# Graph layer: weighted neighbour means, then two attention layers with normalisation

A Trainium2 kernel in raw Bass, and a series of changes to it. Each change is traced through the code, then its result is given.

The kernel sorts 53125 edges into 464 chunks of 128 and handles them in quads of `QUAD` = 4 chunks, with four quads to a turn. Pool gathers node rows from DRAM tables by indirect DMA. In `attend`, ScalarE builds one-hot blocks in `oh`, the PE transposes them into PSUM bank 0 or 1, ScalarE copies them to `ohT`, and the PE multiplies `ohT` with the source scores into bank 2 or 3. VectorE adds the gathered scores, ScalarE takes the exponential, VectorE weights the messages (in layer "2" the one-hots), the PE sums them per group of two chunks in banks 4 to 7, and VectorE adds the sums to `work`. Counting semaphores such as `ohT_psum`, `ohT_ready`, `ssrc_ready` and `sum_free` order each hand-over, and most buffers have two halves used in turn.

## The inputs

The reference program's inputs, by name, type and shape:

~~~text
x: float32 [3125, 256]
src: int32 [53125]
dst: int32 [53125]
edge_weight: float32 [53125]
L1_gnn_W_heads: float32 [8, 64, 256]
L1_gnn_b_heads: float32 [8, 64]
L1_gnn_a_heads: float32 [8, 128]
L1_gnn_g_heads: float32 [8, 64]
L1_gnn_beta_heads: float32 [8, 64]
L1_gnn_W_out: float32 [256, 512]
L1_gnn_b_out: float32 [256]
L1_gnn_a_out: float32 [512]
L1_gnn_g_out: float32 [256]
L1_gnn_beta_out: float32 [256]
~~~

## The kernel

This version passes the check below. Parts that the changes do not touch are left out, as marked.

~~~python
import concourse.bass as bass
from concourse import mybir
from contextlib import ExitStack
F32 = mybir.dt.float32
I32 = mybir.dt.int32
BF16 = mybir.dt.bfloat16
FP16 = mybir.dt.float16
U16 = mybir.dt.uint16
ALU = mybir.AluOpType
ACT = mybir.ActivationFunctionType
AX = mybir.AxisListType
P = 128
N = 3125
C = 256
HALF = C // 2
E = 53125
HEADS, D = 8, 64
HD = HEADS * D
T = -(-N // P)
LAST = N - (T - 1) * P
COLS = 420
FULL = E // COLS
TAIL = E - FULL * COLS
GP = 2
GROUPS = (E + T * (GP * P - 1)) // (GP * P)
CHUNKS = GROUPS * GP
QUAD = 4
QUADS = CHUNKS // QUAD
UNROLL = 4
SLOTS = UNROLL * QUAD
TILE_AT = 4
ROUNDS = CHUNKS // SLOTS
W1 = HD + HEADS
W2 = C + 1
BATCH = 10
BATCHES = COLS // BATCH
CUT = (0, 14 * SLOTS, CHUNKS)
WIDEST = max(CUT[1], CHUNKS - CUT[1])
SPREAD = 52
RING = 2
FIELDS = 6 * P
SLOT_W = BATCH * (FIELDS + WIDEST) // 2
BLOCK = 5
EPS = 1e-5
ALPHA = 0.2
assert CHUNKS % SLOTS == 0 and CHUNKS <= 512 and P * COLS >= E and FULL < P and COLS % BATCH == 0
assert SLOT_W <= 12 * HD and T % BLOCK == 0 and all(c % 2 == 0 for c in CUT)
def build(nc, x, src, dst, edge_weight, W_heads, b_heads, a_heads, g_heads, beta_heads,
          W_out, b_out, a_out, g_out, beta_out, out):
    ctx = ExitStack()
    with ctx:
        def sb(name, shape, dt=F32):
            return ctx.enter_context(nc.sbuf_tensor(name, shape, dt))
        def sem(name):
            return ctx.enter_context(nc.semaphore(name))
        ctx.enter_context(nc.allow_non_contiguous_dma(reason="small weight vectors"))
        bank = [ctx.enter_context(nc.psum_tensor(f"bank{i}", [P, 512], F32)) for i in range(8)]
        turned = [bank[i][:, 0:QUAD * P // 2].bitcast(BF16) for i in range(2)]
        table_a = nc.dram_tensor("table_a", (T * P, HALF), F32, kind="Internal").ap()
        table_b = nc.dram_tensor("table_b", (T * P, HALF), F32, kind="Internal").ap()
        table_1 = nc.dram_tensor("table_1", (T * P, W1), F32, kind="Internal").ap()
        table_2 = nc.dram_tensor("table_2", (T * P, W2), F32, kind="Internal").ap()
        iota_f = sb("iota_f", [P, 512])
        iota_lane = sb("iota_lane", [P, P], BF16)
        iota_chunk = sb("iota_chunk", [P, CHUNKS], FP16)
        row_i = sb("row_i", [P, 1], I32)
        row_f = sb("row_f", [P, 1])
        ident = sb("ident", [P, P])
        ident_bf = sb("ident_bf", [P, P], BF16)
        before = sb("before", [P, P])
        ones = sb("ones", [P, COLS])
        eps = sb("eps", [P, 1])
        scratch = sb("scratch", [P, 12 * HD])
        def carve(at, a, b):
            return scratch[:, at:at + a * b].rearrange("p (a b) -> p a b", a=a)
        in_tile = scratch[:, 0:T * COLS // 2].bitcast(BF16).rearrange("p (t c) -> p t c", t=T)
        msg = carve(0, 2 * QUAD, HD)
        square = carve(0, 4, HD)
        neg_exp = carve(4 * HD, 2, HD)
        final = carve(6 * HD, 4, C)
        prep = scratch[:, T * COLS // 2:T * COLS // 2 + 2 * COLS].bitcast(I32)
        ohT = scratch[:, 8 * HD:9 * HD].bitcast(BF16).rearrange("p (a b) -> p a b", a=2)
        featT = carve(10 * HD, 2, HD)
        off_by = carve(10 * HD, 2 * QUAD, P)
        scratch2 = sb("scratch2", [P, 7 * COLS])
        def row_of(n, width=COLS):
            return scratch2[:, n * COLS:n * COLS + width]
        lo_i, tile_f, pos, pos_i = row_of(0).bitcast(I32), row_of(1), row_of(2), row_of(3).bitcast(I32)
        rank = row_of(4, 2 * COLS).rearrange("p (a c) -> p a c", a=2)
        mask_now = row_of(6).bitcast(BF16).rearrange("p (a c) -> p a c", a=2)
        s_odd, s_node = row_of(4, WIDEST), row_of(5, WIDEST)
# ... lines 92 to 96 left out
        xs = sb("xs", [P, T, C])
        work = sb("work", [P, T, HD])
        stats = sb("stats", [P, T, 6])
        mv = sb("mv", [P, T, 2])
        rstd = sb("rstd", [P, T])
        nbias = sb("nbias", [P, T])
        norm = work[:, :, 0:C]
        acc = {"S": work[:, :, C:C + HALF + 1], "D": work[:, :, 0:HALF + 1]}
        s_src1 = sb("s_src1", [P, T, HEADS])
        s_src2 = sb("s_src2", [P, T, 1])
        s_rest = [scratch[:, 9 * HD + i * T * HEADS:9 * HD + (i + 1) * T * HEADS].rearrange("p (t h) -> p t h", h=HEADS) for i in range(2)]
        given = sb("given", [P, 15, COLS])
        nat = {"src": given[:, 0, :].bitcast(I32), "dst": given[:, 1, :].bitcast(I32)}
        nat_w = given[:, 2, :]
        def pairs(row, dt):
            return given[:, row, :].bitcast(dt).rearrange("p (c two) -> p c two", two=2)
        bits = [prep[:, 0:COLS], prep[:, COLS:2 * COLS], given[:, 14, :].bitcast(I32)]
        w_part = [pairs(3 + f, BF16) for f in range(3)]
        lane = {"S": pairs(6, BF16), "D": pairs(10, BF16)}
        chunk = {"S": pairs(7, FP16), "D": pairs(11, FP16)}
# ... lines 117 to 128 left out
        def ring_field(slot, f, dt=BF16):
            a = (scratch if slot == 0 else sort_ring)[:, f * BATCH * P // 2:(f + 1) * BATCH * P // 2]
            return a.bitcast(dt).rearrange("p (j c) -> p j c", c=P)
# ... lines 132 to 144 left out
        def row_slots(a, n):
            return (rows_near if a < SLOTS // 2 else rows_far)[:, a % (SLOTS // 2):a % (SLOTS // 2) + n, :]
        oh = sb("oh", [P, SLOTS, P])
        oh_flat = oh[:, :, :].rearrange("p a c -> p (a c)")
        wh = oh_flat[:, 0:4 * C].rearrange("p (k c) -> p k c", c=C)
        wo = oh_flat[:, 4 * C:4 * C + 2 * HD].rearrange("p (k c) -> p k c", c=HD)
        score = sb("score", [P, 2, QUAD * HEADS])
        lrelu = sb("lrelu", [P, 2, QUAD * HEADS])
        e_att = sb("e_att", [P, 2, QUAD * HEADS])
        gains = sort_ring[:, 0:3 * (HD + C)]
        s_parts = sort_ring[:, 3 * (HD + C):3 * (HD + C) + 3 * T * HEADS // 2].bitcast(BF16).rearrange("p (f t h) -> p f t h", f=3, h=HEADS)
        gh, betah = gains[:, 0:HD], gains[:, HD:2 * HD]
        go, betao = gains[:, 2 * HD:2 * HD + C], gains[:, 2 * HD + C:2 * (HD + C)]
        bias = {"1": gains[:, 2 * (HD + C):2 * (HD + C) + HD], "2": gains[:, 2 * (HD + C) + HD:3 * (HD + C)]}
        whT = sb("whT", [P, 2, HD])
        ah = sb("ah", [P, 4 * 2 * HEADS])
        ahT = sb("ahT", [P, 2, 2 * HEADS])
        bh_col = sb("bh_col", [P, 4])
        bah = sb("bah", [1, 2 * HEADS])
        woT = sb("woT", [P, 4, C + 2])
        ao = sb("ao", [P, 4])
# ... lines 166 to 212 left out
        z_ready = {o: sem(f"z_ready_{o}") for o in "12"}
        lrelu_ready = {o: sem(f"lrelu_ready_{o}") for o in "12"}
        e_ready = {o: sem(f"e_ready_{o}") for o in "12"}
        msg_ready = {o: sem(f"msg_ready_{o}") for o in "12"}
        featT_psum = {o: sem(f"featT_psum_{o}") for o in "12"}
        featT_ready = {o: sem(f"featT_ready_{o}") for o in "12"}
        dense_psum = {o: sem(f"dense_psum_{o}") for o in "12"}
        dense_dve = {o: sem(f"dense_dve_{o}") for o in "12"}
        acc_cleared = sem("acc_cleared")
        s_split = sem("s_split")
        head_sum = sem("head_sum")
        centred = sem("centred")
        squared = sem("squared")
        square_used = sem("square_used")
        scaled = sem("scaled")
        gained = sem("gained")
        offset_added = sem("offset_added")
        exp_ready = sem("exp_ready")
        z_done = sem("z_done")
        final_ready = sem("final_ready")
        q_out = [sem(f"q_out{i}") for i in range(4)]
        def batch_after(step):
            return (step + 1) * BATCHES // SPREAD - 1 if step < SPREAD and (step + 1) * BATCHES // SPREAD > step * BATCHES // SPREAD else None
        def part_beside(phase, step):
            if phase == 0 and step >= CUT[1] // QUAD:
                return 2, "D", 0, batch_after(step - CUT[1] // QUAD)
            return (1, "S", 1, batch_after(step)) if phase == 0 else (3, "D", 1, batch_after(step))
        def tile_numbers(engine, o, at, n):
            return nc.values_load_multi_w_load_instructions(
                group_tile[o][0:1, bass.ds(at, n)], engines=[engine], min_val=0, max_val=T - 1,
                skip_runtime_bounds_check_because="clamped to T - 1 when made")[1]
        block = ctx.enter_context(nc.Block())
        @block.sync
        def _(sp):
# ... lines 247 to 274 left out
            for o, table, width, landed in (("1", table_1, W1, tab_1), ("2", table_2, W2, tab_2)):
                for t in range(T):
                    sp.wait_ge(dense_dve[o], t + 1)
                    sp.dma_start(table[t * P:(t + 1) * P, :], stage[:, t % 2, 0:width]).then_inc(landed[t % 2], 16)
            for t in range(T):
                n = P if t < T - 1 else LAST
# ... lines 281 to 285 left out
        def _(pool):
            nc.gpsimd.iota(iota_i[:, :], pattern=[[1, 512]], base=0, channel_multiplier=0).then_inc(iota_made, 1)
            nc.gpsimd.iota(row_i[:, :], pattern=[[0, 1]], base=0, channel_multiplier=1).then_inc(iota_made, 1)
            nc.gpsimd.memset(xs[:, T - 1, :], 0.0).then_inc(pad_row, 1)
            nc.gpsimd.memset(work[:, :, C:HD], 0.0).then_inc(acc_zeroed, 1)
            def gather(table, to, order, c):
                nc.gpsimd.indirect_dma_start(
                    out=to, out_offset=None, in_=table[:, :],
                    in_offset=bass.IndirectOffsetOnAxis(ap=s_idx[order][:, c:c + 1], axis=0),
                ).then_inc(gathered[c % SLOTS], 16)
            def gather_layer0(phase, order, table):
                for c in range(CHUNKS):
                    if c in CUT:
                        pool.wait_ge(edges_sorted, phase * 2 + CUT.index(c) + 1)
                    pool.wait_ge(chunks_summed, phase * CHUNKS + c + 1)
                    gather(table, rows0[:, c % SLOTS, 0:HALF], order, c)
            def gather_layer1(o, table, width):
                for c in range(CHUNKS):
                    if c >= SLOTS and o == "1":
# ... lines 305 to 309 left out
            def link(ins):
                linked[0] += 1
                ins.then_inc(pool_chain, 1)
                pool.wait_ge(pool_chain, linked[0])
            g = nc.gpsimd
            def both(a):
                return a.unsqueeze(2).to_broadcast([P, COLS, 2])
# ... lines 317 to 325 left out
            def index_fields(o, n):
                pool.wait_ge(bits_made, n)
                g.tensor_copy(half_index[o], both(bits[0]))
                link(g.tensor_tensor(bits[1], bits[1], bits[2], ALU.add))
                g.tensor_scalar(odd_and_lo[o], bits[1], 1.0, None, ALU.add).then_inc(fields_made, 1)
# ... lines 331 to 337 left out
            gather_layer0(1, "D", table_b)
            def clear(o, t, width):
                pool.wait_ge(featT_psum[o], t + 1)
                nc.gpsimd.memset(work[:, t, 0:width], 0.0).then_inc(acc_cleared, 1)
            for t in range(T):
                clear("1", t, HD)
# ... lines 344 to 347 left out
            for t in range(T):
                pool.wait_ge(head_sum, t + 1)
                y = work[:, t, :].rearrange("p (h d) -> p h d", h=HEADS)
                nc.gpsimd.tensor_tensor(y, y, head_mean[:, t, :].unsqueeze(2).to_broadcast([P, HEADS, D]), ALU.subtract).then_inc(centred, 1)
            LAG = 4
            for t in range(T + LAG):
# ... lines 354 to 365 left out
        def _(act):
            def place_fields(part, o, b):
                n = part * BATCHES + b
                act.wait_ge(lane_ready, n + 1)
                for j in range(BATCH):
                    c = b * BATCH + j
                    last = nc.scalar.activation(oh_i2[n % RING][:, j, :], oh_lane[n % RING][:, j, :], ACT.Copy,
                                                scale=odd_and_lo[o][:, c:c + 1])
                last.then_inc(fields_ready, 1)
            def scale_rows(o, phase, q):
                for k in range(QUAD):
                    c, slot = q * QUAD + k, (q * QUAD + k) % SLOTS
                    act.wait_ge(gathered[slot], 16 * (phase * ROUNDS + c // SLOTS + 1))
                    nc.scalar.activation(rows0[:, slot, 0:HALF], rows0[:, slot, 0:HALF], ACT.Copy,
                                         scale=s_w[o][:, c:c + 1]).then_inc(rows_scaled, 1)
            def normalise(t):
                nc.scalar.activation(norm[:, bass.ds(t, 1), :].rearrange("p t c -> p (t c)"), xs[:, bass.ds(t, 1), :].rearrange("p t c -> p (t c)"),
                                     ACT.Relu, bias=nbias[:, bass.ds(t, 1)], scale=rstd[:, bass.ds(t, 1)]).then_inc(normed, 1)
            act.wait_ge(pe_chain, 1)
            for m in range(2):
# ... lines 386 to 407 left out
            def evacuate_features(o, t, nk):
                act.wait_ge(featT_psum[o], t + 1)
                if t >= 2:
                    act.wait_ge(dense_psum[o], t - 1)
                nc.scalar.copy(featT[:, t % 2, 0:nk], bank[t % 2][:, 0:nk]).then_inc(featT_ready[o], 1)
# ... lines 413 to 423 left out
            def attend(o):
                heads = HEADS if o == "1" else 1
                def one_hots(q, u):
                    side = u % 2 * QUAD
                    if not isinstance(q, int) or q >= 2:
                        act.wait_ge(oh_ready[o], q - 1)
                    for k in range(QUAD):
                        last = nc.scalar.activation(off_by[:, side + k, :], iota_f[:, 0:P], ACT.Abs, scale=-1.0,
                                                    bias=s_lo["S"][:, bass.ds(q * QUAD + k, 1)])
                    last.then_inc(off_made[o], 1)
                    act.wait_ge(off_made[o], q + 1)
                    nc.scalar.activation(oh[:, u % UNROLL * QUAD:(u % UNROLL + 1) * QUAD, :], off_by[:, side:side + QUAD, :], ACT.Relu,
                                         scale=-1.0, bias=ones[:, 0:1]).then_inc(oh_ready[o], 1)
                def transposed(q, u):
                    act.wait_ge(ohT_psum[o], q + 1)
                    nc.scalar.activation(ohT[:, u % 2, :], turned[u % 2], ACT.Copy).then_inc(ohT_ready[o], 1)
                def weights(q, u):
                    act.wait_ge(lrelu_ready[o], q + 1)
                    nc.scalar.activation(e_att[:, u % 2, 0:QUAD * heads], lrelu[:, u % 2, 0:QUAD * heads], ACT.Exp,
                                         scale=-1.0).then_inc(e_ready[o], 1)
                def turn(i):
                    for u in range(UNROLL):
                        q = i * UNROLL + u
                        if not isinstance(i, int) or q + 1 < QUADS:
                            weights(i * UNROLL + (u + 1), u + 1)
                        if not isinstance(i, int) or q + 2 < QUADS:
                            transposed(i * UNROLL + (u + 2), u)
                        if not isinstance(i, int) or q + 3 < QUADS:
                            if not isinstance(i, int) or q >= 1:
                                act.wait_ge(sum_ready[o], i * (2 * UNROLL) + 2 * u)
                            one_hots(i * UNROLL + (u + 3), u + 3)
                act.wait_ge(dense_psum[o], T)
                for q in range(3):
                    one_hots(q, q)
                transposed(0, 0)
                transposed(1, 1)
                weights(0, 0)
                turn(0)
                for i in range(1, ROUNDS - 1):
                    turn(i)
                turn(ROUNDS - 1)
# ... lines 465 to 489 left out
            for t in range(T + 2):
                if t < T:
                    act.wait_ge(gained, T + t + 1)
                    nc.scalar.activation(work[:, t, 0:C], work[:, t, 0:C], ACT.Copy, scale=rstd[:, t:t + 1]).then_inc(scaled, 1)
                if t >= 2:
                    elu_exponential(T + t - 2, (T + t) % 2, work[:, t - 2, 0:C])
        @block.tensor
        def _(pe):
            def prefix(n):
                pe.wait_ge(counted, T * (n + 1))
                nc.tensor.matmul(bank[6][:, 0:T], before[:, :], count[:, :], start=True, stop=True)
                nc.tensor.matmul(bank[7][:, 0:T], ones[:, 0:P], count[:, :], start=True, stop=True).then_inc(offsets, 1)
                pe.wait_ge(tiles_found, n + 1)
                for j in range(2):
                    last = nc.tensor.matmul(bank[7][0:1, (2 + j) * P:(3 + j) * P], tile_of[:, j:j + 1], ident[:, :],
                                            start=True, stop=True)
                last.then_inc(tiles_in_row, 1)
            pe.wait_ge(consts_made, 1)
            prefix(0)
            pe.wait_ge(q_weights, 16 * 9)
            for k in range(4):
                for m in range(2):
# ... lines 512 to 527 left out
            for k in range(2):
                last = nc.tensor.matmul(bank[5][0:1, 16:18], bo_col[:, k:k + 1], ao[:, k:k + 3:2],
                                        start=(k == 0), stop=(k == 1))
            last.then_inc(pe_chain, 1)
            def place(part, h, b):
                n, at, to = part * BATCHES + b, CUT[h], CUT[h + 1]
                if b == 0 and part >= 2:
                    pe.wait_ge(edges_sorted, part - 1)
                pe.wait_ge(col_ready, n + 1)
                pe.wait_ge(fields_ready, n + 1)
                for j in range(BATCH):
                    start, stop = b == 0 and j == 0, b == BATCHES - 1 and j == BATCH - 1
# ... lines 540 to 543 left out
                    last = nc.tensor.matmul(bank[2][:, at:to], oh_i2[n % RING][:, j, :], chunks, start=start, stop=stop)
                last.then_inc(col_free, 1)
            def sum_rows(o, phase, q):
                pe.wait_ge(oh_ready[o], q + 1)
                for k in range(QUAD):
                    c = q * QUAD + k
                    g, slot = c // GP, c % SLOTS
                    if k % GP == 0:
                        pe.wait_ge(sum_free[o], g + 1)
                    pe.wait_ge(rows_scaled, phase * CHUNKS + c + 1)
                    nc.tensor.matmul(bank[4 + g % 4][:, 0:HALF + 1], oh[:, slot, :], rows0[:, slot, :],
                                     start=(k % GP == 0), stop=(k % GP == GP - 1)).then_inc(chunks_summed, 1)
            pe.wait_ge(w_evac, 1)
            for b in range(BATCHES):
                place(0, 0, b)
                if b == 14:
                    prefix(1)
            for o, phase in (("S", 0), ("D", 1)):
                for q in range(QUADS):
                    sum_rows(o, phase, q)
                    part, po, h, b = part_beside(phase, q)
                    if b is not None:
                        place(part, h, b)
            def dense(o, nk, width, rhs, rhs_s, b_s, ns, feats_ready, feat):
                for t in range(T + 1):
                    if t < T:
                        feats_ready(t)
                        if t >= 2:
                            pe.wait_ge(featT_ready[o], t - 1)
                        for k in range(nk):
                            last = nc.tensor.transpose(bank[t % 2][:, k * P:(k + 1) * P], feat[:, t, k * P:(k + 1) * P], ident[:, :])
                        last.then_inc(featT_psum[o], 1)
                    if t >= 1:
                        u = t - 1
                        pe.wait_ge(featT_ready[o], u + 1)
                        if u >= 2:
                            pe.wait_ge(dense_dve[o], u - 1)
                        for k in range(nk):
                            last = nc.tensor.matmul(bank[2 + u % 2][:, 0:width], featT[:, u % 2, k * P:(k + 1) * P], rhs[:, k, :],
                                                    start=(k == 0), stop=(k == nk - 1 and rhs_s is not None))
                        if rhs_s is None:
                            last = nc.tensor.matmul(bank[2 + u % 2][:, width - ns:width], ones[0:1, 0:P], b_s[0:1, :], start=False, stop=True)
                        else:
                            nc.tensor.matmul(bank[4 + u % 2][:, 0:ns], ones[0:1, 0:P], b_s[0:1, :], start=True, stop=False)
                            for k in range(nk):
                                last = nc.tensor.matmul(bank[4 + u % 2][:, 0:ns], featT[:, u % 2, k * P:(k + 1) * P], rhs_s[:, k, :],
                                                        start=False, stop=(k == nk - 1))
                        last.then_inc(dense_psum[o], 1)
            def attend(o):
                heads, width = (HEADS, HD) if o == "1" else (1, C)
                def transposed(q, u):
                    pe.wait_ge(oh_ready[o], q + 1)
                    for k in range(QUAD):
                        upper = oh[:, u % UNROLL * QUAD + k, :].bitcast(BF16)[:, 1:2 * P:2]
                        last = nc.tensor.transpose(turned[u % 2][:, k * P:(k + 1) * P], upper, ident_bf[:, :])
                    last.then_inc(ohT_psum[o], 1)
                def source_scores(q, u, tiles):
                    pe.wait_ge(ohT_ready[o], q + 1)
                    if q == 0:
                        pe.wait_ge(s_split, int(o))
                    for k in range(QUAD):
                        for f in range(3):
                            last = nc.tensor.matmul(bank[2 + u % 2][:, k * heads:(k + 1) * heads], ohT[:, u % 2, k * P:(k + 1) * P],
                                                    s_parts[:, f, bass.ds(tiles[k // 2], 1), 0:heads].rearrange("p t h -> p (t h)"),
                                                    start=(f == 0), stop=(f == 2))
                    last.then_inc(ssrc_ready[o], 1)
                def sums(q, u):
                    for k in range(QUAD):
                        if k % GP == 0:
                            pe.wait_ge(sum_free[o], q * 2 + (k // GP + 1))
                        pe.wait_ge(msg_ready[o], q * QUAD + (k + 1))
                        m = msg[:, u % 2 * QUAD + k, 0:width]
                        if o == "1":
                            lanes, rows = oh[:, u * QUAD + k, :], m
                        else:
                            lanes, rows = m[:, 0:P], row_slots(u * QUAD + k, 1)[:, 0, 0:width]
                        mm = nc.tensor.matmul(bank[4 + u % 2 * 2 + k // GP][:, 0:width], lanes, rows,
                                              start=(k % GP == 0), stop=(k % GP == GP - 1))
                        if k % GP == GP - 1:
                            mm.then_inc(sum_ready[o], 1)
                def turn(i):
                    n = 2 * UNROLL if not isinstance(i, int) or i < ROUNDS - 1 else 2 * UNROLL - 2
                    tiles = tile_numbers(mybir.EngineType.PE, "S", i * (2 * UNROLL) + (TILE_AT + 2), n)
                    for u in range(UNROLL):
                        q = i * UNROLL + u
                        if not isinstance(i, int) or q + 1 < QUADS:
                            source_scores(i * UNROLL + (u + 1), u + 1, tiles[2 * u:2 * u + 2])
                        if not isinstance(i, int) or q + 2 < QUADS:
                            transposed(i * UNROLL + (u + 2), u + 2)
                        sums(q, u)
                transposed(0, 0)
                transposed(1, 1)
                source_scores(0, 0, tile_numbers(mybir.EngineType.PE, "S", TILE_AT, 2))
                turn(0)
                for i in range(1, ROUNDS - 1):
                    turn(i)
                turn(ROUNDS - 1)
            dense("1", 2, HD, whT, ahT, bah, 2 * HEADS, lambda t: pe.wait_ge(normed, T + t + 1), norm)
            pe.wait_ge(dense_dve["1"], T)
            attend("1")
            dense("2", 4, C + 2, woT, None, bao, 2, lambda t: pe.wait_ge(z_done, t + 1), work)
            pe.wait_ge(dense_dve["2"], T)
            attend("2")
        @block.vector
        def _(dve):
            v = nc.vector
            linked = [0]
            def link(ins):
                linked[0] += 1
                ins.then_inc(dve_chain, 1)
                dve.wait_ge(dve_chain, linked[0])
# ... lines 655 to 663 left out
            dve.wait_ge(iota_made, 2)
            link(v.tensor_copy(iota_f[:, :], iota_i[:, :]))
            link(v.tensor_copy(row_f[:, :], row_i[:, :]))
            link(v.tensor_scalar(pad_at[:, :], row_f[:, :], float(-FULL), 0.0, ALU.add, ALU.max))
            link(v.tensor_scalar(pad_at[:, :], pad_at[:, :], float(COLS), float(P * CHUNKS + 1), ALU.mult, ALU.add))
            v.tensor_copy(group_no[:, 0:1], row_f[:, :])
            v.tensor_scalar(group_no[:, 1:2], row_f[:, :], float(P), None, ALU.add)
            v.tensor_copy(iota_lane[:, :], iota_i[:, 0:P])
            v.tensor_copy(iota_chunk[:, :], iota_i[:, 0:CHUNKS])
            v.tensor_scalar(ident[:, :], iota_f[:, 0:P], row_f[:, :], None, ALU.is_equal)
            v.tensor_scalar(ident_bf[:, :], iota_f[:, 0:P], row_f[:, :], None, ALU.is_equal)
            link(v.tensor_scalar(before[:, :], iota_f[:, 0:P], row_f[:, :], None, ALU.is_gt))
            dve.sem_inc(consts_made, 1)
            dve.sem_inc(chunks_summed, SLOTS)
            dve.sem_inc(col_free, RING)
            for o in "SD":
                dve.sem_inc(sum_free[o], 4)
            def tile_statistics(t):
                v.bn_stats(stats[:, bass.ds(t, 1), :].rearrange("p t c -> p (t c)"),
                           xs[:, bass.ds(t, 1), :].rearrange("p t c -> p (t c)")).then_inc(stats_ready, 1)
            def tile_moments(t, before):
                dve.wait_ge(stats_ready, t + (before + 1))
                v.bn_aggr(mv[:, t, :], stats[:, t, :]).then_inc(moments_ready, 1)
            def scales(n, a, b):
                dve.wait_ge(std_ready, n + 1)
                link(v.reciprocal(rstd[:, a:b], rstd[:, a:b]))
                v.scalar_tensor_tensor(out=nbias[:, a:b], in0=mv[:, a:b, 0], scalar=-1.0, in1=rstd[:, a:b],
                                       op0=ALU.mult, op1=ALU.mult).then_inc(nb_ready, 1)
            def at_t(a, t):
                return a[:, bass.ds(t, 1), :].rearrange("p t c -> p (t c)")
            def split_key(key):
                link(v.tensor_scalar(lo_i[:, :], key, 7, None, ALU.logical_shift_right))
                link(v.tensor_copy(tile_f[:, :], lo_i[:, :]))
            def index_bits(key, other):
                v.tensor_scalar(bits[0], other, 1, None, ALU.logical_shift_right)
                v.tensor_scalar(bits[1], other, 1, 7, ALU.bitwise_and, ALU.logical_shift_left)
                v.tensor_scalar(bits[2], key, P - 1, None, ALU.bitwise_and).then_inc(bits_made, 1)
            def count_tile(t, mask):
                v.tensor_scalar(mask, tile_f[:, :], float(t), 0.0, ALU.is_equal, ALU.add,
                                accum_out=count[:, t:t + 1]).then_inc(counted, 1)
# ... lines 704 to 710 left out
            def mask_tile(t):
                v.tensor_scalar(mask_now[:, t % 2, :], tile_f[:, :], float(t), None, ALU.is_equal).then_inc(masked, 1)
            def rank_tile_again(t, before):
                dve.wait_ge(masked, t + 1)
                return rank_tile(t, mask_now[:, t % 2, :], before, (lambda: mask_tile(t + 1)) if t + 1 < T else None)
            def first_positions(n):
# ... lines 717 to 730 left out
                link(v.tensor_scalar(pos[:, :], iota_f[:, 0:COLS], pad_at[:, :], None, ALU.add))
            def chunks_and_lanes(o, n, last):
                if last is not None:
                    link(last)
# ... lines 735 to 741 left out
                v.tensor_copy(group_tile[o][0:1, TILE_AT:], bank[7][0:1, 2 * P:2 * P + GROUPS])
            def place_batch(part, o, h, b):
                n, width = part * BATCHES + b, CUT[h + 1] - CUT[h]
                slot, cols = n % RING, slice(b * BATCH, (b + 1) * BATCH)
                def two(a):
                    return a.rearrange("p j (c two) -> p j c two", two=2)
                def along(a, w):
                    return a[:, cols, :].unsqueeze(2).to_broadcast([P, BATCH, w // 2, 2])
                def across(a, w):
                    return a.rearrange("p (c two) -> p c two", two=2).unsqueeze(1).to_broadcast([P, BATCH, w // 2, 2])
                dve.wait_ge(col_free, n + 1)
                v.tensor_tensor(two(oh_lane[slot]), across(iota_lane[:, :], P), along(lane[o], P), ALU.is_equal).then_inc(lane_ready, 1)
                v.tensor_tensor(two(oh_chunk[slot][:, :, 0:width]), across(iota_chunk[:, CUT[h]:CUT[h + 1]], width),
                                along(chunk[o], width), ALU.is_equal)
# ... lines 756 to 758 left out
                v.tensor_tensor(two(oh_i1[slot]), two(oh_lane[slot]), along(half_index[o], P), ALU.mult).then_inc(col_ready, 1)
            def merge(part, o, h):
                at, to = CUT[h], CUT[h + 1]
                odd, node = s_odd[:, 0:to - at], s_node[:, 0:to - at]
                dve.wait_ge(col_free, RING + (part + 1) * BATCHES)
                link(v.tensor_scalar(node, bank[2][:, at:to], -1.0, None, ALU.add))
                link(v.tensor_scalar(odd, node, float(P), None, ALU.is_ge))
# ... lines 766 to 769 left out
            def one_hots(o, phase, q):
                dve.wait_ge(chunks_summed, phase * CHUNKS + q * QUAD + QUAD)
                v.tensor_tensor(oh[:, q * QUAD % SLOTS:q * QUAD % SLOTS + QUAD, :],
                                iota_f[:, 0:P].unsqueeze(1).to_broadcast([P, QUAD, P]),
                                s_lo[o][:, q * QUAD:(q + 1) * QUAD].unsqueeze(2).to_broadcast([P, QUAD, P]),
                                ALU.is_equal).then_inc(oh_ready[o], 1)
            def add_group(o, acc, tile, g, psum, banks):
                dve.wait_ge(sum_free[o], g + banks)
                a = acc[:, bass.ds(tile, 1), :].rearrange("p t c -> p (t c)")
                v.tensor_add(a, a, psum).then_inc(sum_free[o], 1)
            def add_sums(o, phase, q, tiles):
                for j in range(2):
                    g = q * 2 + j
                    dve.wait_ge(chunks_summed, SLOTS + phase * CHUNKS + GP * (g + 1))
                    add_group(o, acc[o], tiles[j], g, bank[4 + g % 4][:, 0:HALF + 1], 4)
# ... lines 785 to 801 left out
            def degrees(o):
                link(v.tensor_scalar(rdeg[:, :, :], acc[o][:, :, HALF:HALF + 1], 1.0, None, ALU.max))
                link(v.reciprocal(rdeg[:, :, :], rdeg[:, :, :]))
            def add_means(o, half, a, b):
                mean = acc[o][:, a:b, 0:HALF]
                link(v.tensor_tensor(mean, mean, rdeg[:, a:b, :].to_broadcast([P, b - a, HALF]), ALU.mult))
                link(v.tensor_tensor(half[:, a:b, :], half[:, a:b, :], mean, ALU.add))
# ... lines 809 to 846 left out
            def means_between(q):
                if q == 56:
                    degrees("S")
                if q >= 60 and q % 4 == 0 and (q - 60) // 4 < T // BLOCK:
                    t = (q - 60) // 4 * BLOCK
                    add_means("S", xs[:, :, 0:HALF], t, t + BLOCK)
            layer0("D", 1, means_between)
            degrees("D")
            def dense(o, width, ns, s_src, landed, t):
                dve.wait_ge(dense_psum[o], t + 1)
                if t >= 2:
                    dve.wait_ge(landed[t % 2], 16 * (t // 2))
                v.tensor_tensor(stage[:, t % 2, 0:width], bank[2 + t % 2][:, 0:width], bias[o], ALU.add)
                s = bank[4 + t % 2][:, 0:2 * ns] if o == "1" else bank[2 + t % 2][:, width:width + 2]
                v.tensor_copy(s_src[:, t, :], s[:, 0:ns])
                v.tensor_copy(stage[:, t % 2, width:width + ns], s[:, ns:2 * ns]).then_inc(dense_dve[o], 1)
            dve.wait_ge(q_gains, 16 * 6)
            for b in range(T // BLOCK + 2):
# ... lines 865 to 868 left out
                for t in range(b * BLOCK, (b + 1) * BLOCK):
                    if b < T // BLOCK:
                        tile_statistics(t)
                    if b >= 2:
                        dense("1", HD, HEADS, s_src1, tab_1, t - 2 * BLOCK)
                if b < T // BLOCK:
                    for t in range(b * BLOCK, (b + 1) * BLOCK):
                        tile_moments(t, T)
            def attend(o):
                heads, width = (HEADS, HD) if o == "1" else (1, C)
                acc = work[:, :, 0:width]
                dve.sem_inc(sum_free[o], 4)
                part, rest = [s_parts[:, f, :, 0:heads] for f in range(3)], [r[:, :, 0:heads] for r in s_rest]
                s_src = s_src1 if o == "1" else s_src2
                link(v.tensor_copy(part[0], s_src[:, :, :]))
                link(v.tensor_tensor(rest[0], s_src[:, :, :], part[0], ALU.subtract))
                link(v.tensor_copy(part[1], rest[0]))
                link(v.tensor_tensor(rest[1], rest[0], part[1], ALU.subtract))
                v.tensor_copy(part[2], rest[1]).then_inc(s_split, 1)
                def scores(i, q, u):
                    n = QUAD * heads
                    dve.wait_ge(ssrc_ready[o], q + 1)
                    for k in range(QUAD):
                        b = u % UNROLL * QUAD + k
                        dve.wait_ge(gathered[b], i * 16 + 16 * ((1 + int(o)) * ROUNDS + 1 + u // UNROLL))
                    v.tensor_tensor(score[:, u % 2, 0:n].rearrange("p (k h) -> p k h", h=heads),
                                    bank[2 + u % 2][:, 0:n].rearrange("p (k h) -> p k h", h=heads),
                                    row_slots(u % UNROLL * QUAD, QUAD)[:, :, width:width + heads], ALU.add).then_inc(z_ready[o], 1)
                    dve.wait_ge(z_ready[o], q + 1)
                    v.scalar_tensor_tensor(out=lrelu[:, u % 2, 0:n], in0=score[:, u % 2, 0:n], scalar=ALPHA,
                                           in1=score[:, u % 2, 0:n], op0=ALU.mult, op1=ALU.max).then_inc(lrelu_ready[o], 1)
                def messages(q, u):
                    dve.wait_ge(e_ready[o], q + 1)
                    for k in range(QUAD):
                        row = row_slots(u * QUAD + k, 1)[:, 0, 0:width]
                        e, m = e_att[:, u % 2, k * heads:(k + 1) * heads], msg[:, u % 2 * QUAD + k, 0:width]
                        if heads == 1:
                            ins = v.tensor_scalar(m[:, 0:P], oh[:, u * QUAD + k, :], e, None, ALU.mult)
                        else:
                            ins = v.tensor_tensor(m.rearrange("p (h d) -> p h d", h=heads),
                                                  row.rearrange("p (h d) -> p h d", h=heads),
                                                  e.unsqueeze(2).to_broadcast([P, heads, D]), ALU.mult)
                        ins.then_inc(msg_ready[o], 1)
                def add_groups(q, u, tiles):
                    for j in range(2):
                        dve.wait_ge(sum_ready[o], q * 2 + (j + 1))
                        add_group(o, acc, tiles[j], q * 2 + j, bank[4 + u % 2 * 2 + j][:, 0:width], 4)
                def turn(i):
                    tiles = tile_numbers(mybir.EngineType.DVE, "S", i * (2 * UNROLL) + (TILE_AT - 2), 2 * UNROLL)
                    for u in range(UNROLL):
                        q, static = i * UNROLL + u, isinstance(i, int)
                        messages(q, u)
                        if not static or q + 1 < QUADS:
                            scores(i, i * UNROLL + (u + 1), u + 1)
                        if not static or q >= 1:
                            add_groups(i * UNROLL + (u - 1), u - 1, tiles[2 * u:2 * u + 2])
                scores(0, 0, 0)
                turn(0)
                for i in range(1, ROUNDS - 1):
                    turn(i)
                turn(ROUNDS - 1)
                add_groups(QUADS - 1, UNROLL - 1, tile_numbers(mybir.EngineType.DVE, "S", TILE_AT + GROUPS - 2, 2))
            dve.wait_ge(acc_cleared, T)
            dve.wait_ge(dense_dve["1"], T)
            attend("1")
            dve.wait_ge(sum_free["1"], GROUPS + 4)
            def per_head(a):
                return a.rearrange("p (h d) -> p h d", h=HEADS)
            LAG = 3
            for t in range(T + LAG):
                if t < T:
                    link(v.tensor_reduce(head_mean[:, t, :], per_head(work[:, t, :]), AX.X, ALU.add))
                    v.tensor_scalar(head_mean[:, t, :], head_mean[:, t, :], 1.0 / D, None, ALU.mult).then_inc(head_sum, 1)
# ... lines 942 to 947 left out
            def elu(n, slot, y):
                dve.wait_ge(exp_ready, n + 1)
                return v.scalar_tensor_tensor(out=y, in0=neg_exp[:, slot, 0:y.shape[-1]], scalar=-1.0, in1=y, op0=ALU.add, op1=ALU.max)
            for t in range(T + 8):
                if t < T:
                    y = per_head(work[:, t, :])
                    v.tensor_tensor(y, y, head_var[:, t, :].unsqueeze(2).to_broadcast([P, HEADS, D]), ALU.mult).then_inc(scaled, 1)
                if 2 <= t < T + 2:
                    dve.wait_ge(gained, t - 1)
                    v.tensor_tensor(work[:, t - 2, :], work[:, t - 2, :], betah[:, :], ALU.add).then_inc(offset_added, 1)
                if 5 <= t < T + 5:
                    elu(t - 5, (t - 5) % 2, work[:, t - 5, :]).then_inc(z_done, 1)
                if t >= 8:
                    dense("2", C, 1, s_src2, tab_2, t - 8)
            dve.wait_ge(acc_cleared, 2 * T)
            dve.wait_ge(dense_dve["2"], T)
            attend("2")
            dve.wait_ge(sum_free["2"], GROUPS + 4)
            def finish(t):
                y = work[:, t, 0:C]
                elu(T + t, (T + t) % 2, y).then_inc(z_done, 1)
                dve.wait_ge(z_done, T + t + 1)
                if t >= 4:
                    dve.wait_ge(q_out[t % 4], 16 * (t // 4))
                v.tensor_tensor(final[:, t % 4, :], y, xs[:, t, :], ALU.add).then_inc(final_ready, 1)
# ... lines 973 to 977 left out
            for t in range(T):
                v.scalar_tensor_tensor(out=work[:, t, 0:C], in0=work[:, t, 0:C], scalar=mv[:, t, 0:1], in1=go[:, :],
                                       op0=ALU.subtract, op1=ALU.mult).then_inc(gained, 1)
                if t == 0:
                    dve.wait_ge(std_ready, 3 + T // BLOCK)
# ... lines 983 to 987 left out
_INS = ["x", "src", "dst", "edge_weight", "L1_gnn_W_heads", "L1_gnn_b_heads", "L1_gnn_a_heads", "L1_gnn_g_heads",
        "L1_gnn_beta_heads", "L1_gnn_W_out", "L1_gnn_b_out", "L1_gnn_a_out", "L1_gnn_g_out", "L1_gnn_beta_out"]
def kernel(**inputs):
# ... lines 991 to 996 left out
    for name in _INS:
        a = _np.ascontiguousarray(inputs[name])
        arrays[f"in_{name}"] = a
        args.append(nc.dram_tensor(f"in_{name}", a.shape, _mybir.dt.from_np(a.dtype), kind="ExternalInput").ap())
    args.append(nc.dram_tensor("out_x", (N, C), _mybir.dt.float32, kind="ExternalOutput").ap())
# ... lines 1002 to 1004 left out
~~~

## The check

Each version is built for the chip and then run in the instruction-level simulator with its race detector on. The run must end, and the outputs must be finite and agree with the reference within bounds. A version can fail by a data race (a PSUM bank conflict among them), a semaphore race, a deadlock, NaN or inf, wrong values, a read of memory that it has not written, or a refusal by the build. The simulator fills memory that was never written with NaN and refuses most reads of bytes that still belong to an earlier tile.

## Change 1, to the kernel above

~~~diff
--- before.py
+++ after.py
@@ -436,7 +436,7 @@
                                          scale=-1.0, bias=ones[:, 0:1]).then_inc(oh_ready[o], 1)
                 def transposed(q, u):
                     act.wait_ge(ohT_psum[o], q + 1)
-                    nc.scalar.activation(ohT[:, u % 2, :], turned[u % 2], ACT.Copy).then_inc(ohT_ready[o], 1)
+                    nc.scalar.activation(ohT[:, u % 2, :], bank[u % 2][:, :], ACT.Copy).then_inc(ohT_ready[o], 1)
                 def weights(q, u):
                     act.wait_ge(lrelu_ready[o], q + 1)
                     nc.scalar.activation(e_att[:, u % 2, 0:QUAD * heads], lrelu[:, u % 2, 0:QUAD * heads], ACT.Exp,
@@ -590,12 +590,11 @@
                                                         start=False, stop=(k == nk - 1))
                         last.then_inc(dense_psum[o], 1)
             def attend(o):
-                heads, width = (HEADS, HD) if o == "1" else (1, C)
+                heads, width, s_src = (HEADS, HD, s_src1) if o == "1" else (1, C, s_src2)
                 def transposed(q, u):
                     pe.wait_ge(oh_ready[o], q + 1)
                     for k in range(QUAD):
-                        upper = oh[:, u % UNROLL * QUAD + k, :].bitcast(BF16)[:, 1:2 * P:2]
-                        last = nc.tensor.transpose(turned[u % 2][:, k * P:(k + 1) * P], upper, ident_bf[:, :])
+                        last = nc.tensor.transpose(bank[u % 2][:, k * P:(k + 1) * P], oh[:, u % UNROLL * QUAD + k, :], ident[:, :])
                     last.then_inc(ohT_psum[o], 1)
                 def source_scores(q, u, tiles):
                     pe.wait_ge(ohT_ready[o], q + 1)
~~~

The PE now transposes the fp32 `oh` blocks against `ident` into `bank[u % 2]`, ScalarE copies that bank into `ohT`, and PE `attend` also binds `s_src`. Two things are to be checked: whether the transposes and the copy agree on element width and columns of `bank[u % 2]`, and whether the bf16 `ohT` still holds exactly the one-hots that `source_scores` multiplies with `s_parts`.

Each transpose takes a 128 × 128 fp32 block of `oh` with fp32 `ident`. The Trainium skill's page "PSUM — Partial Sum Buffer" states that transposes write the input dtype uncast, so a block fills 128 fp32 words. Four blocks fill columns 0 to 511, the whole bank that `bank[u % 2][:, :]` reads. The increment of `ohT_psum[o]` sits on the fourth transpose, and ScalarE waits for `q + 1`. The bank is rewritten for quad q + 2 only after `source_scores` for q + 1 has waited for `ohT_ready[o]` at q + 2, when copy q has ended.

ScalarE fills `oh` with relu(1 - |lane - `s_lo`|). Both operands are whole numbers, so every element is 0 or 1, exact in bf16. `ohT` is 512 fp32 words seen as 2 × 512 bf16, so one copy fills one half, and column `k * P` + e is edge e of block `k`, the slice that `source_scores` takes. That half is rewritten for q + 2 after `ohT_psum[o]` reaches q + 3, which the PE signals behind `source_scores` for q. The new `s_src` is read by no instruction.

Verdict: it passes the check.

Result: the version passed the check.

## Change 2, on top of change 1

~~~diff
--- before.py
+++ after.py
@@ -436,7 +436,7 @@
                                          scale=-1.0, bias=ones[:, 0:1]).then_inc(oh_ready[o], 1)
                 def transposed(q, u):
                     act.wait_ge(ohT_psum[o], q + 1)
-                    nc.scalar.activation(ohT[:, u % 2, :], bank[u % 2][:, :], ACT.Copy).then_inc(ohT_ready[o], 1)
+                    nc.scalar.activation(ohT[:, u % 2, :], turned[u % 2], ACT.Copy).then_inc(ohT_ready[o], 1)
                 def weights(q, u):
                     act.wait_ge(lrelu_ready[o], q + 1)
                     nc.scalar.activation(e_att[:, u % 2, 0:QUAD * heads], lrelu[:, u % 2, 0:QUAD * heads], ACT.Exp,
~~~

The ScalarE copy in `transposed` goes back to reading the bf16 view `turned[u % 2]`, while the PE still writes fp32 transposes into `bank[u % 2]`. Two things are to be checked: whether each bf16 element of `turned[u % 2]` is one element of the transposed `oh`, and whether the bytes that `turned[u % 2]` spans cover all `QUAD` blocks that `source_scores` takes from `ohT`.

The PE writes fp32 words into `bank[u % 2]`. An fp32 1.0 is 0x3F800000: its low half is 0 and its high half, 0x3F80, is bf16 1.0. Through the bf16 view, element 2j is always 0 and element 2j + 1 is the value of word j. Half of the elements of `turned[u % 2]` are thus no element of the transposed `oh`.

`turned` spans `0:QUAD * P // 2`, that is words 0 to 255, which hold blocks 0 and 1. Blocks 2 and 3 lie in words 256 to 511 and never reach `ohT`. `source_scores` takes 128 columns per `k`, so `k` 0 and 1 each get half of block 0, and `k` 2 and 3 each get half of block 1. Those last two are multiplied with the scores of `tiles[1]`, although block 1 belongs to `tiles[0]`.

Every even edge therefore gets source score 0, and an odd edge e of `k` 0 gets that of edge (e - 1) / 2. All words read were written and are 0 or 1, and the waits are unchanged, so nothing turns nonfinite or races. The attention weights in both layers belong to the wrong edges, and the output has wrong values.

Verdict: it gives wrong values.

Result: the version gave wrong values.

~~~text
output 0 (3125, 256): relative error 6.426e-02 (under 2e-2 is asked for); farthest at (1088, 237): 0.3955932855606079 for 1.6099746227264404
~~~

## Change 3, on top of change 1

~~~diff
--- before.py
+++ after.py
@@ -55,7 +55,6 @@
             return ctx.enter_context(nc.semaphore(name))
         ctx.enter_context(nc.allow_non_contiguous_dma(reason="small weight vectors"))
         bank = [ctx.enter_context(nc.psum_tensor(f"bank{i}", [P, 512], F32)) for i in range(8)]
-        turned = [bank[i][:, 0:QUAD * P // 2].bitcast(BF16) for i in range(2)]
         table_a = nc.dram_tensor("table_a", (T * P, HALF), F32, kind="Internal").ap()
         table_b = nc.dram_tensor("table_b", (T * P, HALF), F32, kind="Internal").ap()
         table_1 = nc.dram_tensor("table_1", (T * P, W1), F32, kind="Internal").ap()
@@ -66,7 +65,6 @@
         row_i = sb("row_i", [P, 1], I32)
         row_f = sb("row_f", [P, 1])
         ident = sb("ident", [P, P])
-        ident_bf = sb("ident_bf", [P, P], BF16)
         before = sb("before", [P, P])
         ones = sb("ones", [P, COLS])
         eps = sb("eps", [P, 1])
@@ -79,7 +77,7 @@
         neg_exp = carve(4 * HD, 2, HD)
         final = carve(6 * HD, 4, C)
         prep = scratch[:, T * COLS // 2:T * COLS // 2 + 2 * COLS].bitcast(I32)
-        ohT = scratch[:, 8 * HD:9 * HD].bitcast(BF16).rearrange("p (a b) -> p a b", a=2)
+        ohT = carve(8 * HD, 2, QUAD * P)
         featT = carve(10 * HD, 2, HD)
         off_by = carve(10 * HD, 2 * QUAD, P)
         scratch2 = sb("scratch2", [P, 7 * COLS])
@@ -104,7 +102,6 @@
         acc = {"S": work[:, :, C:C + HALF + 1], "D": work[:, :, 0:HALF + 1]}
         s_src1 = sb("s_src1", [P, T, HEADS])
         s_src2 = sb("s_src2", [P, T, 1])
-        s_rest = [scratch[:, 9 * HD + i * T * HEADS:9 * HD + (i + 1) * T * HEADS].rearrange("p (t h) -> p t h", h=HEADS) for i in range(2)]
         given = sb("given", [P, 15, COLS])
         nat = {"src": given[:, 0, :].bitcast(I32), "dst": given[:, 1, :].bitcast(I32)}
         nat_w = given[:, 2, :]
@@ -152,7 +149,6 @@
         lrelu = sb("lrelu", [P, 2, QUAD * HEADS])
         e_att = sb("e_att", [P, 2, QUAD * HEADS])
         gains = sort_ring[:, 0:3 * (HD + C)]
-        s_parts = sort_ring[:, 3 * (HD + C):3 * (HD + C) + 3 * T * HEADS // 2].bitcast(BF16).rearrange("p (f t h) -> p f t h", f=3, h=HEADS)
         gh, betah = gains[:, 0:HD], gains[:, HD:2 * HD]
         go, betao = gains[:, 2 * HD:2 * HD + C], gains[:, 2 * HD + C:2 * (HD + C)]
         bias = {"1": gains[:, 2 * (HD + C):2 * (HD + C) + HD], "2": gains[:, 2 * (HD + C) + HD:3 * (HD + C)]}
@@ -219,7 +215,6 @@
         dense_psum = {o: sem(f"dense_psum_{o}") for o in "12"}
         dense_dve = {o: sem(f"dense_dve_{o}") for o in "12"}
         acc_cleared = sem("acc_cleared")
-        s_split = sem("s_split")
         head_sum = sem("head_sum")
         centred = sem("centred")
         squared = sem("squared")
@@ -598,13 +593,10 @@
                     last.then_inc(ohT_psum[o], 1)
                 def source_scores(q, u, tiles):
                     pe.wait_ge(ohT_ready[o], q + 1)
-                    if q == 0:
-                        pe.wait_ge(s_split, int(o))
                     for k in range(QUAD):
-                        for f in range(3):
-                            last = nc.tensor.matmul(bank[2 + u % 2][:, k * heads:(k + 1) * heads], ohT[:, u % 2, k * P:(k + 1) * P],
-                                                    s_parts[:, f, bass.ds(tiles[k // 2], 1), 0:heads].rearrange("p t h -> p (t h)"),
-                                                    start=(f == 0), stop=(f == 2))
+                        last = nc.tensor.matmul(bank[2 + u % 2][:, k * heads:(k + 1) * heads], ohT[:, u % 2, k * P:(k + 1) * P],
+                                                s_src[:, bass.ds(tiles[k // 2], 1), :].rearrange("p t h -> p (t h)"),
+                                                start=True, stop=True)
                     last.then_inc(ssrc_ready[o], 1)
                 def sums(q, u):
                     for k in range(QUAD):
@@ -670,7 +662,6 @@
             v.tensor_copy(iota_lane[:, :], iota_i[:, 0:P])
             v.tensor_copy(iota_chunk[:, :], iota_i[:, 0:CHUNKS])
             v.tensor_scalar(ident[:, :], iota_f[:, 0:P], row_f[:, :], None, ALU.is_equal)
-            v.tensor_scalar(ident_bf[:, :], iota_f[:, 0:P], row_f[:, :], None, ALU.is_equal)
             link(v.tensor_scalar(before[:, :], iota_f[:, 0:P], row_f[:, :], None, ALU.is_gt))
             dve.sem_inc(consts_made, 1)
             dve.sem_inc(chunks_summed, SLOTS)
@@ -877,13 +868,6 @@
                 heads, width = (HEADS, HD) if o == "1" else (1, C)
                 acc = work[:, :, 0:width]
                 dve.sem_inc(sum_free[o], 4)
-                part, rest = [s_parts[:, f, :, 0:heads] for f in range(3)], [r[:, :, 0:heads] for r in s_rest]
-                s_src = s_src1 if o == "1" else s_src2
-                link(v.tensor_copy(part[0], s_src[:, :, :]))
-                link(v.tensor_tensor(rest[0], s_src[:, :, :], part[0], ALU.subtract))
-                link(v.tensor_copy(part[1], rest[0]))
-                link(v.tensor_tensor(rest[1], rest[0], part[1], ALU.subtract))
-                v.tensor_copy(part[2], rest[1]).then_inc(s_split, 1)
                 def scores(i, q, u):
                     n = QUAD * heads
                     dve.wait_ge(ssrc_ready[o], q + 1)
@@ -928,7 +912,6 @@
                 turn(ROUNDS - 1)
                 add_groups(QUADS - 1, UNROLL - 1, tile_numbers(mybir.EngineType.DVE, "S", TILE_AT + GROUPS - 2, 2))
             dve.wait_ge(acc_cleared, T)
-            dve.wait_ge(dense_dve["1"], T)
             attend("1")
             dve.wait_ge(sum_free["1"], GROUPS + 4)
             def per_head(a):
@@ -959,7 +942,6 @@
                 if t >= 8:
                     dense("2", C, 1, s_src2, tab_2, t - 8)
             dve.wait_ge(acc_cleared, 2 * T)
-            dve.wait_ge(dense_dve["2"], T)
             attend("2")
             dve.wait_ge(sum_free["2"], GROUPS + 4)
             def finish(t):
~~~

`ohT` becomes fp32, `source_scores` multiplies it directly with `s_src1` or `s_src2`, and the bf16 split, `s_split` and two DVE waits on `dense_dve` are removed. Two things are to be checked: whether the remaining waits still order every access that `s_split` and those `dense_dve` waits ordered, and whether the larger `ohT` overlaps no bytes of `scratch` that are live during `attend`.

`s_src1` and `s_src2` are written in DVE `dense` by `v.tensor_copy(s_src[:, t, :], s[:, 0:ns])`. The next copy carries `.then_inc(dense_dve[o], 1)`, and the Trainium skill's page "PSUM — Partial Sum Buffer" gives VectorE a strict FIFO queue, the order on which the SP's store of `stage` already rests. The PE runs `pe.wait_ge(dense_dve["1"], T)`, and likewise for "2", directly before `attend`, so 25 increments stand ahead of its first read. The removed DVE waits guarded the split's reads, which are gone. They also held `dve.sem_inc(sum_free[o], 4)` behind the reads of banks 2 to 5 in DVE `dense`, but the PE writes banks 2 to 7 in `attend` only behind its own wait.

`carve(8 * HD, 2, QUAD * P)` covers words 4096 to 5119 of `scratch`. `msg` ends at word 4095, and `off_by` starts at 5120. Of the added words, 4608 to 5119, the first 400 held `s_rest`, whose accesses left with the split, and no printed view that `attend` uses holds the rest. `place` reads the sort ring ahead of `dense` in PE order, and ScalarE writes `ohT` only after `ohT_psum[o]`. Stationary and moving operands are both fp32, and each `k` is one complete matmul into its own columns.

Verdict: it passes the check.

Result: the version passed the check.
